# A change to a kernel

A Trainium2 kernel in Tile for eight cores. Each change is traced through the code before it is run; then its result is given, and at the end why.

## The inputs

From the reference program:

~~~python
kernel_name = 'mk_early_fusion_d1_tok_img256_r4_fdeaf4'
~~~

The reference program's inputs, by name, type and shape, before any split over the cores:

~~~text
x: bfloat16 [8, 64, 128, 64]
txt: bfloat16 [8, 32, 64]
L0_tok_W: bfloat16 [64, 1152]
L0_attn_w_qkv: bfloat16 [192, 64]
L0_attn_w_proj: bfloat16 [64, 64]
L0_attn_b_proj: bfloat16 [64]
L0_ffn_gate_w: bfloat16 [64, 8]
L0_ffn_gate_b: bfloat16 [8]
L0_ffn_W1: bfloat16 [8, 64, 128]
L0_ffn_b1: bfloat16 [8, 128]
L0_ffn_W2: bfloat16 [8, 128, 64]
L0_ffn_b2: bfloat16 [8, 64]
~~~

## The kernel

This version passes the check below. Lines that stand in the diff are not repeated here, as marked.

~~~python
import numpy as np
import concourse.bass as bass
import concourse.tile as tile
from concourse import mybir
F32 = mybir.dt.float32
F16 = mybir.dt.float16
BF16 = mybir.dt.bfloat16
I32 = mybir.dt.int32
ALU = mybir.AluOpType
ACTF = mybir.ActivationFunctionType
# ... lines 11 to 16 stand in the diff
def kernel(tc, ins, outs):
    nc = tc.nc
    x, txt = ins["x"], ins["txt"]
    out = outs[0]
    p = np.arange(16)[None, :]
    f = np.arange(9)[:, None]
    ang = 2 * np.pi * f * p / 16
    dft_np = np.concatenate([np.cos(ang) / 4, -np.sin(ang) / 4], 0).astype(np.float16)
# ... lines 25 to 30 stand in the diff
    c_const = nc.inline_tensor(const_np, name="c_const")
    with (
        tc.sbuf_pool(name="const", bufs=1) as cp,
        tc.sbuf_pool(name="work", bufs=2) as wk,
        tc.sbuf_pool(name="pp", bufs=4) as ppool,
        tc.psum_pool(name="ps", bufs=2) as ps,
        tc.psum_pool(name="pm", bufs=3) as pm,
        tc.psum_pool(name="po", bufs=1) as po,
        tc.manual_schedule(engines={ENG.PE, ENG.Activation, ENG.DVE, ENG.SP}),
    ):
        eps = cp.tile([128, 1], F32, name="eps")
        nc.vector.memset(eps[:], 1e-5)
        warm = cp.tile([128, 1], F32, name="warm")
        nc.scalar.activation(warm[:], eps[:], ACTF.Sqrt)
        dft = cp.tile([18, 16], F16, name="dft")
        nc.sync.dma_start(out=dft[:], in_=c_dft[:, :])
        wf = cp.tile([18, 64, 64], BF16, name="wf")
        nc.sync.dma_start(out=wf[:], in_=ins["L0_tok_W"][:, :].rearrange("d (r c) -> r d c", r=18))
# ... lines 49 to 55 stand in the diff
        nc.gpsimd.dma_start(out=wqkv[:], in_=ins["L0_attn_w_qkv"][:, :].rearrange("(s r) c -> r s c", s=3))
        tx = cp.tile([32, 64], BF16, name="tx")
        nc.gpsimd.dma_start(out=tx[:], in_=txt[0])
        xs = cp.tile([128, 17, 4, 64], BF16, name="xs")
        xv = x[0].rearrange("c (n h j) v -> h c n (j v)", n=16, h=2, j=4)
        xsf = xs[:].rearrange("p n j v -> p n (j v)")
# ... lines 62 to 78 stand in the diff
        nc.sync.dma_start(out=b2[:], in_=ins["L0_ffn_b2"][:, :])
        wqT = cp.tile([64, 4, 32], BF16, name="wqT")
        wkT = cp.tile([64, 4, 32], BF16, name="wkT")
        nc.vector.memset(wqT[:], 0.0)
        nc.vector.memset(wkT[:], 0.0)
        vbd = cp.tile([128, 4, 17], F16, name="vbd")
        nc.vector.memset(vbd[:], 0.0)
        kbd = cp.tile([128, 4, 32], BF16, name="kbd")
        nc.vector.memset(kbd[:], 0.0)
        qbd = cp.tile([128, 4, 32], BF16, name="qbd")
        nc.vector.memset(qbd[:], 0.0)
        nmx = cp.tile([128, 1056], BF16, name="nmx")
        nc.vector.memset(nmx[:], 0.0)
        kone = cp.tile([128, 1], F32, name="kone")
# ... lines 93 to 100 stand in the diff
            nc.gpsimd.memset(vbd[32 * h:32 * h + 32, h, 16:17], 1.0)
        wvT = cp.tile([64, 64], BF16, name="wvT")
# ... lines 103 to 114 stand in the diff
        h_sb = cp.tile([128, 9, 64], F32, name="h_sb")
        h1 = cp.tile([128, 9, 64], F32, name="h1")
        obs = {
            0: cp.tile([128, 5, 64], BF16, name="ob0"),
# ... lines 119 to 125 stand in the diff
            P = src.shape[0]
            st = wk.tile([128, 4, 6], F32, name="st" + tag, tag="st")
            mv = wk.tile([128, 4, 2], F32, name="mv" + tag, tag="mv", bufs=4)
            for i in range(n):
                nc.vector.bn_stats(st[:P, i, :], src[:, i, :])
            for i in range(n):
                nc.vector.bn_aggr(mv[:P, i, :], st[:P, i, :])
            return mv
        def rstd_act(mv, P, n, tag):
            v = wk.tile([128, 4], F32, name="v" + tag, tag="v")
            y = wk.tile([128, 4], F32, name="y" + tag, tag="y", bufs=4)
            nc.scalar.activation(v[:P, :n], mv[:P, :n, 1], ACTF.Sqrt, bias=eps[:P])
            nc.vector.reciprocal(y[:P, :n], v[:P, :n])
            return y
        def rstd_dve(mv, P, n, tag):
            v = wk.tile([128, 4], F32, name="v" + tag, tag="v")
            y = wk.tile([128, 4], F32, name="y" + tag, tag="y", bufs=4)
            t = wk.tile([128, 4], F32, name="t" + tag, tag="t")
            ti = wk.tile([128, 4], I32, name="ti" + tag, tag="ti")
            nc.vector.tensor_scalar(v[:P, :n], mv[:P, :n, 1], 1e-5, None, op0=ALU.add)
            nc.vector.tensor_scalar(ti[:P, :n], v[:P, :n].bitcast(I32), 1, None, op0=ALU.logical_shift_right)
            nc.vector.tensor_scalar(y[:P, :n].bitcast(I32), ti[:P, :n], -1.0, float(0x5F3759DF), op0=ALU.mult, op1=ALU.add)
            for _ in range(2):
                nc.vector.tensor_tensor(t[:P, :n], y[:P, :n], y[:P, :n], op=ALU.mult)
                nc.vector.scalar_tensor_tensor(t[:P, :n], t[:P, :n], -0.5, v[:P, :n], op0=ALU.mult, op1=ALU.mult)
                nc.vector.scalar_tensor_tensor(y[:P, :n], t[:P, :n], 1.5, y[:P, :n], op0=ALU.add, op1=ALU.mult)
            return y
        def apply(src, dst, mv, y, i0, n):
            P = src.shape[0]
            for i in range(n):
                d, sr = dst[:, i], src[:, i, :]
                if len(d.shape) == 3:
                    sr = sr.unsqueeze(1).to_broadcast([P, 2, 64])
                nc.vector.tensor_scalar(d, sr, mv[:P, i0 + i, 0:1], y[:P, i0 + i:i0 + i + 1], op0=ALU.subtract, op1=ALU.mult)
        def transposes(src, n, tag):
            P = src.shape[0]
            tp = misc([64, 512], F16, "tp" + tag)
# ... lines 163 to 183 stand in the diff
        nc.vector.tensor_scalar(wqT[:, :, 1:17], wt[:, 0, :].rearrange("p (h d) -> p h d", h=4), 0.25, None, op0=ALU.mult)
        nc.vector.tensor_copy(wkT[:, :, 1:17], wt[:, 1, :].rearrange("p (h d) -> p h d", h=4))
        wq2 = wqT[:].rearrange("p h d -> p (h d)")
        wk2 = wkT[:].rearrange("p h d -> p (h d)")
        gr = misc([64, 2, 64], F32, "gr")
        for i, w in enumerate((wqT, wkT)):
            wd = cp.tile([64, 64], BF16, name=f"wd{i}")
            nc.gpsimd.tensor_copy(wd[:].rearrange("p (h d) -> p h d", h=4), w[:, :, 1:17])
            nc.tensor.matmul(gr[:, i, :], lhsT=wd[:], rhs=wd[:], start=True, stop=True)
        nc.vector.tensor_copy(wvT[:], wt[:, 2, :])
        nc.vector.tensor_copy(h_sb[0:32, 8, :], tx[:])
# ... lines 195 to 211 stand in the diff
        rs = cp.tile([64, 1], F32, name="rs")
        nc.vector.tensor_reduce(rs[:], gk[:], axis=AX.X, op=ALU.add)
        hself = cp.tile([64, 4], F32, name="hself")
        nc.gpsimd.tensor_copy(hself[:], hsel)
# ... lines 216 to 239 stand in the diff
            kB = cp.tile([128, 1056], BF16, name="kB")
            hc = cp.tile([128, 2, 64], F32, name="hcB")
# ... lines 242 to 248 stand in the diff
                apply(hc[:], hb[:], mv, y, 0, 2)
                tp = transposes(hb[:], 2, f"B{c}")
                nc.vector.tensor_copy(hnB[:, 256 * c:256 * c + 256], tp[:, 0:256])
            nc.vector.tensor_copy(hnB[:, 1024:1056], hnT[:, 1024:1056])
            for lo in (0, 352, 704):
                qk = ps.tile([128, 2, 512], F32, tag="s", name=f"qkB{lo}")
                nc.tensor.matmul(qk[:, 0, 0:352], lhsT=wq2, rhs=hnB[:, lo:lo + 352], start=True, stop=True)
                nc.tensor.matmul(qk[:, 1, 0:352], lhsT=wk2, rhs=hnB[:, lo:lo + 352], start=True, stop=True)
                nc.vector.tensor_copy(qB[:, lo:lo + 352], qk[:, 0, 0:352])
                nc.vector.tensor_copy(kB[:, lo:lo + 352], qk[:, 1, 0:352])
            nm = cp.tile([128, 4, 32], BF16, name="nmB")
            nc.vector.memset(nm[:], 0.0)
            ma = cp.tile([128, 2], F32, name="maB")
            for t in range(9):
                P = 32 if t == 8 else 128
                for h in range(4):
                    r = slice(32 * h, 32 * h + 32)
                    lq = qB[r, 128 * t:128 * t + P]
                    s = ps.tile([128, 2, 512], F32, tag="s", name=f"sB{t}_{h}")
                    for j in range(2):
                        nc.tensor.matmul(s[0:P, j, :], lhsT=lq, rhs=kB[r, 512 * j:512 * j + 512], start=True, stop=True)
                    s2 = misc([128, 32], F32, f"sxB{t}_{h}")
                    nc.tensor.matmul(s2[0:P], lhsT=lq, rhs=kB[r, 1024:1056], start=True, stop=True)
                    nc.vector.tensor_reduce(ma[0:P, 0:1], s[0:P].rearrange("p a b -> p (a b)"), axis=AX.X, op=ALU.max)
                    nc.vector.tensor_reduce(ma[0:P, 1:2], s2[0:P], axis=AX.X, op=ALU.max)
                    nc.vector.tensor_tensor(ma[0:P, 0:1], ma[0:P, 0:1], ma[0:P, 1:2], op=ALU.max)
                    nc.vector.tensor_scalar(nm[0:P, h, 0:1], ma[0:P, 0:1], -1.0, None, op0=ALU.mult)
                nt = misc([128, 128], BF16, f"ntB{t}")
                nc.tensor.transpose(nt[:, 0:P], nm[0:P].rearrange("p h d -> p (h d)"), identb[0:P, 0:P])
# ... lines 278 to 296 stand in the diff
                nc.tensor.matmul(vp[:, t, :], lhsT=hnT[:, 256 * c + 128 * t:256 * c + 128 * t + 128], rhs=wvT[:], start=True, stop=True)
            nc.vector.tensor_copy(va[:, 2 * c:2 * c + 2, :, 0:16], vp[:].rearrange("p t (h d) -> p t h d", h=4))
        kbd2 = kbd[:].rearrange("p h d -> p (h d)")
        qbd2 = qbd[:].rearrange("p h d -> p (h d)")
        def front_text():
            qk_t = misc([128, 128], F32, "qk_t")
            tcols = hnT[:, 1024:1056]
            nc.tensor.matmul(qk_t[:, 0:32], lhsT=wq2, rhs=tcols, start=True, stop=True)
            nc.tensor.matmul(qk_t[:, 32:64], lhsT=wk2, rhs=tcols, start=True, stop=True)
            for h in range(4):
                r = slice(32 * h, 32 * h + 32)
                nc.tensor.matmul(qk_t[r, 64:80], lhsT=tcols, rhs=wvT[:, 16 * h:16 * h + 16], start=True, stop=True)
            for h in range(4):
                r = slice(32 * h, 32 * h + 32)
                nc.vector.tensor_tensor(qbd[r, h, :], qk_t[r, 0:32], nmx[r, 1024:1056], op=ALU.add)
                nc.vector.tensor_scalar(kbd[r, h, :], qk_t[r, 32:64], kone[r], None, op0=ALU.add)
                nc.vector.tensor_copy(vbd[r, h, 0:16], qk_t[r, 64:80])
            wp = misc([64, 64], BF16, "wp")
            nc.tensor.transpose(wp[:], wpn[:], identb[0:64, 0:64])
# ... lines 316 to 333 stand in the diff
        COL = {0: 0, 2: 512, 3: 768, 1: 1024}
        o_ps = {}
        started = set()
        def av(c, idx, lhsT, rhs):
            if c not in o_ps:
                o_ps[c] = po.tile([128, 4, 4, 17], F32, tag="o", name=f"o{c}")
            nc.tensor.matmul(o_ps[c][idx], lhsT=lhsT, rhs=rhs, start=c not in started, stop=False, skip_group_check=True)
            started.add(c)
        class Unit:
            def __init__(self, c, qt, nq, kts, hp):
                self.a = (c, qt, nq, kts, hp)
            def S(self):
# ... lines 346 to 355 stand in the diff
                nc.scalar.activation(self.p[:], self.s[:], ACTF.Exp)
            def AV(self):
                c, qt, nq, kts, hp = self.a
                w = 128 * nq
                for j in range(2):
                    h = 2 * hp + j
                    for ki, kt in enumerate(kts):
                        for t in range(nq):
                            av(c, np.s_[:, qt + t - T0[c], h, :], self.p[:, j, w * ki + 128 * t:w * ki + 128 * t + 128], va[:, kt, h, :])
        class TextKeys:
            def __init__(self, c):
                self.c = c
            def S(self):
                c = self.c
                w = 128 * NT[c]
                self.s = ps.tile([128, 512], F32, tag="s", name=f"sx{c}")
                nc.tensor.matmul(self.s[:, 0:w], lhsT=kbd2, rhs=q_sb[:, COL[c]:COL[c] + w], start=True, stop=True)
            def E(self):
                w = 128 * NT[self.c]
                self.p = ppool.tile([128, 512], BF16, tag="pt", name=f"px{self.c}")
                nc.scalar.activation(self.p[:, 0:w], self.s[:, 0:w], ACTF.Exp)
            def AV(self):
                for t in range(NT[self.c]):
                    av(self.c, np.s_[:, t, :, :], self.p[:, 128 * t:128 * t + 128], vbd[:])
        class TextQueries:
            def S(self):
                self.s = ps.tile([128, 8, 128], F32, tag="s", name="st")
                for kt in range(8):
                    nc.tensor.matmul(self.s[:, kt, :], lhsT=k_sb[:, 128 * kt:128 * kt + 128], rhs=qbd2, start=True, stop=True)
                self.s2 = misc([128, 128], F32, "stt")
                nc.tensor.matmul(self.s2[:], lhsT=kbd2, rhs=qbd2, start=True, stop=True)
            def E(self):
                self.p = ppool.tile([128, 8, 128], BF16, tag="pt", name="ptx")
                nc.scalar.activation(self.p[:], self.s[:], ACTF.Exp)
                self.p2 = ppool.tile([128, 128], BF16, tag="ptt", name="ptt", bufs=1)
                nc.scalar.activation(self.p2[:], self.s2[:], ACTF.Exp)
            def AV(self):
                for h in range(4):
# ... lines 394 to 400 stand in the diff
            rc = wk.tile([128, 16], F32, name=f"rc{c}", tag="rc")
            ov = o[0:P, 0:n].rearrange("p t h d -> p (t h) d")
            nc.vector.reciprocal(rc[0:P, 0:4 * n], ov[:, :, 16])
            on = wk.tile([128, 4, 64], F16, name=f"on{c}", tag="on")
# ... lines 405 to 435 stand in the diff
            z = wk.tile([128, 4, 8], F32, name=f"z{c}", tag="z")
# ... lines 437 to 443 stand in the diff
            nc.vector.tensor_scalar(dn[0:P, 0:n], th[0:P, 0:n], -1.0, 1.0, op0=ALU.mult, op1=ALU.add)
            nc.vector.reciprocal(dn[0:P, 0:n], dn[0:P, 0:n])
            nc.vector.scalar_tensor_tensor(th[0:P, 0:n], th[0:P, 0:n], 1.0, dn[0:P, 0:n], op0=ALU.add, op1=ALU.mult)
            sm = wk.tile([128, 4], F32, name=f"sm{c}", tag="sm")
            nc.vector.tensor_reduce(sm[0:P, 0:n], th[0:P, 0:n], axis=AX.X, op=ALU.add)
            nc.vector.reciprocal(sm[0:P, 0:n], sm[0:P, 0:n])
            nc.vector.tensor_tensor(th[0:P, 0:n], th[0:P, 0:n], mk[0:P, 0:n], op=ALU.mult)
# ... lines 451 to 467 stand in the diff
            def up(self):
                P, c0 = self.P, COL[self.c] + self.P * self.t
                self.s = ps.tile([128, 2, 4, 128], F32, tag="s", name="m" + self.n)
                for e in range(8):
                    j = e % 2
                    nc.tensor.matmul(self.s[:, j, e // 2, 0:P], lhsT=w1c[64 * j:64 * j + 64, e, :], rhs=x2T[64 * j:64 * j + 64, c0:c0 + P], start=True, stop=True)
            def gelu(self):
                P = self.P
                self.hid = wk.tile([128, 2, 4, 128], BF16, name="hid" + self.n, tag="hid", bufs=5)
                nc.scalar.activation(self.hid[:, :, :, 0:P], self.s[:, :, :, 0:P], ACTF.Gelu)
            def down(self):
                P = self.P
                self.y = misc([128, 8, 64], F32, "y" + self.n)
                for e in range(8):
                    nc.tensor.matmul(self.y[0:P, e, :], lhsT=self.hid[:, e % 2, e // 2, 0:P], rhs=w2[:, e, :], start=True, stop=True)
            def scale(self):
# ... lines 484 to 498 stand in the diff
            F = 320 if c == 0 else 64 * n
            every = cp.tile([128, 8, F], BF16, name=f"every{c}")
            with tc.collective(replica_groups=[list(range(8))], shared_outs=[every[:]], sems=1) as cc:
# ... lines 502 to 510 stand in the diff
        for kts in ((0, 1),):
            units += [Unit(0, 0, 2, kts, 0), Unit(0, 0, 2, kts, 1), Unit(0, 2, 2, kts, 0), Unit(0, 2, 2, kts, 1)]
        for kt in range(2, 8):
# ... lines 514 to 537 stand in the diff
        front_v(0)
# ... lines 539 to 599 stand in the diff
~~~

## The check

Each version is built for the chip and then run in the instruction-level simulator with its race detector on. The run must end, and the outputs must be finite and agree with the reference within bounds. A version can fail by a data race, a semaphore race, a deadlock, NaN or inf, wrong values, a read of memory that it has not written, or a refusal by the build. The simulator fills memory that was never written with NaN and refuses most reads of bytes that still belong to an earlier tile. Tile gives a tile its slot at its first write; tiles of one tag take their slots in the order in which the code first writes them, while other ready work may be reordered; a deadlock over slots is found when the kernel is built.

## Change 1, to the kernel above

~~~diff
--- before.py
+++ after.py
@@ -11,6 +11,7 @@
 AX = mybir.AxisListType
 ENG = mybir.EngineType
 SAFE = (74.0 / 64.0) ** 2
+SHIFT = 0.125
 def input_shard_spec():
     m = ("core_a", "core_b", "hbm")
     return {"x": (m, None, None, None), "txt": (m, None, None)}
@@ -25,6 +26,7 @@
     const_np = np.zeros((128, 324), np.float16)
     const_np[:, 0:128] = np.eye(128)
     const_np[0:64, 128:192] = const_np[0:64, 192:256] = np.eye(64) - 1.0 / 64
+    const_np[64, 128:256] = 1.0 / (64 * SHIFT)
     const_np[0:64, 256:320] = np.kron(np.eye(4), np.ones((16, 16)))
     const_np[0:64, 320:324] = np.kron(np.eye(4), np.ones((16, 1)))
     c_dft = nc.inline_tensor(dft_np, name="c_dft")
@@ -49,7 +51,7 @@
         cst = cp.tile([128, 324], F16, name="cst")
         nc.gpsimd.dma_start(out=cst[:], in_=c_const[:, :])
         ident = cst[:, 0:128]
-        cen = cst[0:64, 128:256]
+        cen = cst[0:65, 128:256]
         hmask = cst[0:64, 256:320]
         hsel = cst[0:64, 320:324]
         wqkv = cp.tile([64, 3, 64], BF16, name="wqkv")
@@ -62,17 +64,15 @@
         for lo, hi in ((0, 5), (5, 9), (9, 16)):
             for h in range(2):
                 nc.sync.dma_start(out=xsf[64 * h:64 * h + 64, lo:hi], in_=xv[h][:, lo:hi])
-        w1r = cp.tile([64, 1024], BF16, name="w1r")
-        b1r = cp.tile([1, 1024], BF16, name="b1r")
-        nc.sync.dma_start(out=w1r[:].rearrange("k (e m) -> k e m", e=8), in_=ins["L0_ffn_W1"][:, :, :].rearrange("e k m -> k e m"))
-        nc.sync.dma_start(out=b1r[:].rearrange("k (e m) -> k e m", e=8), in_=ins["L0_ffn_b1"][:, :].unsqueeze(0))
+        w1r = cp.tile([65, 1032], BF16, name="w1r")
+        nc.sync.dma_start(out=w1r[0:64, 0:1024].rearrange("k (e m) -> k e m", e=8), in_=ins["L0_ffn_W1"][:, :, :].rearrange("e k m -> k e m"))
+        nc.sync.dma_start(out=w1r[64:65, 0:1024].rearrange("k (e m) -> k e m", e=8), in_=ins["L0_ffn_b1"][:, :].unsqueeze(0))
+        nc.sync.dma_start(out=w1r[0:64, 1024:1032], in_=ins["L0_ffn_gate_w"][:, :])
+        nc.sync.dma_start(out=w1r[64:65, 1024:1032], in_=ins["L0_ffn_gate_b"][:].unsqueeze(0))
         wpn = cp.tile([64, 64], BF16, name="wpn")
         nc.sync.dma_start(out=wpn[:], in_=ins["L0_attn_w_proj"][:, :])
         wpa = cp.tile([65, 64], BF16, name="wpa")
         nc.sync.dma_start(out=wpa[64:65, :], in_=ins["L0_attn_b_proj"][:].unsqueeze(0))
-        gwa = cp.tile([65, 8], BF16, name="gwa")
-        nc.sync.dma_start(out=gwa[0:64, :], in_=ins["L0_ffn_gate_w"][:, :])
-        nc.sync.dma_start(out=gwa[64:65, :], in_=ins["L0_ffn_gate_b"][:].unsqueeze(0))
         w2 = cp.tile([128, 8, 64], BF16, name="w2")
         nc.sync.dma_start(out=w2[:], in_=ins["L0_ffn_W2"][:, :, :].rearrange("e k m -> k e m"))
         b2 = cp.tile([8, 64], BF16, name="b2")
@@ -93,8 +93,8 @@
         nc.vector.memset(kone[:], 0.0)
         for h in range(4):
             nc.vector.memset(kone[32 * h:32 * h + 1, :], 1.0)
-        on64 = cp.tile([1, 128], BF16, name="on64")
-        nc.gpsimd.memset(on64[:], 1.0 / 64)
+        qm = cp.tile([128, 4, 1024], BF16, name="qm")
+        nc.vector.memset(qm[:], 0.0)
         va = cp.tile([128, 8, 4, 17], F16, name="va")
         nc.gpsimd.memset(va[:, :, :, 16:17], 1.0)
         for h in range(4):
@@ -103,12 +103,10 @@
         for h in range(2):
             nc.gpsimd.tensor_copy(xs[64 * h:64 * h + 64, 16], xs[64:128, 15, 3:4, :].to_broadcast([64, 4, 64]))
         oT = cp.tile([65, 1056], F16, name="oT")
-        nc.gpsimd.memset(oT[64:65, :], 1.0)
-        x2g = cp.tile([65, 1056], F16, name="x2g")
-        nc.gpsimd.memset(x2g[64:65, :], 1.0)
         identb = cp.tile([128, 128], BF16, name="identb")
         x2T = cp.tile([128, 1056], F16, name="x2T")
         w1c = cp.tile([128, 8, 128], F16, name="w1c")
+        gwc = cp.tile([64, 8], F16, name="gwc")
         hnT = cp.tile([64, 1056], F16, name="hnT")
         q_sb = cp.tile([128, 1024], BF16, name="q_sb")
         k_sb = cp.tile([128, 1024], BF16, name="k_sb")
@@ -119,7 +117,6 @@
             2: cp.tile([128, 2, 64], BF16, name="ob2"),
             3: cp.tile([128, 2, 64], BF16, name="ob3"),
         }
-        nc.gpsimd.memset(obs[0][:, 4, :], 0.0)
         def misc(shape, dt, name):
             return pm.tile(shape, dt, tag="m", name=name)
         def stats(src, n, tag):
@@ -163,21 +160,23 @@
             for i in range(n):
                 nc.tensor.transpose(tp[:, i * P:(i + 1) * P], src[:, i, :], ident[0:P, 0:P])
             return tp
-        M = cp.tile([128, 2, 4, 64], F16, name="M")
-        mp = misc([128, 32, 16], F32, "mp")
-        for dd in range(32):
-            nc.tensor.matmul(mp[:, dd, :], lhsT=wf[:, 2 * dd:2 * dd + 2, :].rearrange("r a c -> r (a c)"), rhs=dft[:], start=True, stop=True)
-        mpv = mp[:].rearrange("p d (b h j) -> p h d b j", b=2, h=2, j=4)
-        Mv = M[:].rearrange("p b j (d t) -> p t h d b j" if False else "p b j (d t) -> p t d b j", t=2)
+        M = cp.tile([128, 2, 2, 2, 4, 16], F16, name="M")
+        for g in range(2):
+            mp = misc([128, 16, 16], F32, f"mp{g}")
+            for dd in range(16):
+                d = 32 * g + 2 * dd
+                nc.tensor.matmul(mp[:, dd, :], lhsT=wf[:, d:d + 2, :].rearrange("r a c -> r (a c)"), rhs=dft[:], start=True, stop=True)
+            mpv = mp[:].rearrange("p d (b h j) -> p h b j d", b=2, h=2, j=4)
+            for d2 in range(2):
+                for h in range(2):
+                    src = mpv[64 * d2:64 * d2 + 64, h]
+                    dst = M[64 * h:64 * h + 64, g, d2]
+                    if g == 0:
+                        nc.vector.tensor_copy(dst, src)
+                    else:
+                        nc.scalar.copy(dst, src)
+        Mv = M[:].rearrange("p g t b j d -> p b j g d t")
         nc.vector.tensor_copy(identb[:], ident)
-        for h in range(2):
-            for d2 in range(2):
-                src = mpv[64 * d2:64 * d2 + 64, h]
-                dst = Mv[64 * h:64 * h + 64, d2]
-                if d2 == 0:
-                    nc.vector.tensor_copy(dst, src)
-                else:
-                    nc.scalar.copy(dst, src)
         wt = misc([64, 4, 64], BF16, "wt")
         for s in range(3):
             nc.tensor.transpose(wt[:, s, :], wqkv[:, s, :], identb[0:64, 0:64])
@@ -195,17 +194,17 @@
         mvt = stats(h_sb[0:32, 8:9, :], 1, "t")
         yt = rstd_act(mvt, 32, 1, "t")
         hnt = wk.tile([32, 1, 64], F16, name="hnt", tag="hnt")
-        def tokens(c, hp, i0):
-            for t in range(2):
-                for a in range(2):
-                    k = 0
-                    for b in range(2):
-                        for j in range(4):
-                            nc.tensor.matmul(hp[64 * a:64 * a + 64, i0 + t, :], lhsT=xs[:, 4 * c + 2 * a + t + b, j, :], rhs=M[:, b, j, :], start=(k == 0), stop=(k == 7))
-                            k += 1
+        def tokens(tiles, hp):
+            for t, i in enumerate(tiles):
+                k = 0
+                for b in range(2):
+                    for j in range(4):
+                        for a in range(2):
+                            n = 4 * a + i if i < 4 else 8 + 4 * ((i - 4) // 2) + 2 * a + i % 2
+                            nc.tensor.matmul(hp[64 * a:64 * a + 64, t, :], lhsT=xs[:, n + b, j, :], rhs=Mv[:, b, j], start=(k == 0), stop=(k == 7))
+                        k += 1
         hp01 = misc([128, 4, 64], F32, "hp01")
-        tokens(0, hp01, 0)
-        tokens(1, hp01, 2)
+        tokens(range(4), hp01)
         gk = cp.tile([64, 64], F32, name="gk")
         nc.vector.tensor_tensor(gk[:], gr[:, 1, :], hmask, op=ALU.mult)
         nc.vector.tensor_tensor(gk[:], gr[:, 0, :], gk[:], op=ALU.mult)
@@ -216,24 +215,26 @@
         apply(h_sb[0:32, 8:9, :], hnt[:], mvt, yt, 0, 1)
         fs = misc([1, 4], F32, "fs")
         nc.tensor.matmul(fs[:], lhsT=rs[:], rhs=hself[:], start=True, stop=True)
-        fm = cp.tile([1, 1], F32, name="fm")
-        nc.vector.tensor_reduce(fm[:], fs[:], axis=AX.X, op=ALU.max)
-        flag = cp.tile([1, 1], I32, name="flag")
-        nc.vector.tensor_scalar(flag[:], fm[:], SAFE, None, op0=ALU.is_gt)
-        unsafe = nc.values_load(flag[0:1, 0:1], engines=(ENG.PE, ENG.DVE), min_val=0, max_val=1)
         mv01 = stats(hp01[:], 4, "f01")
         nc.scalar.copy(h_sb[:, 0:4, :], hp01[:])
         y01 = rstd_act(mv01, 128, 4, "f01")
         nc.scalar.activation(warm[:], eps[:], ACTF.Exp)
         hn01 = wk.tile([128, 4, 64], F16, name="hn01", tag="hn")
         apply(hp01[:], hn01[:], mv01, y01, 0, 4)
+        fm = cp.tile([1, 1], F32, name="fm")
+        nc.vector.tensor_reduce(fm[:], fs[:], axis=AX.X, op=ALU.max)
+        flag = cp.tile([1, 1], I32, name="flag")
+        nc.vector.tensor_scalar(flag[:], fm[:], SAFE, None, op0=ALU.is_gt)
+        hp23 = misc([128, 4, 64], F32, "hp23")
+        tokens(range(4, 8), hp23)
+        nc.scalar.copy(h_sb[:, 4:8, :], hp23[:])
         we = ps.tile([128, 2, 512], F32, tag="s", name="we")
         for j in range(2):
-            nc.tensor.matmul(we[:, j, :], lhsT=cen, rhs=w1r[:, 512 * j:512 * j + 512], start=True, stop=False)
-            nc.tensor.matmul(we[:, j, :], lhsT=on64[:], rhs=b1r[:, 512 * j:512 * j + 512], start=False, stop=True)
+            nc.tensor.matmul(we[:, j, :], lhsT=cen, rhs=w1r[:, 512 * j:512 * j + 512], start=True, stop=True)
         nc.scalar.copy(w1c[:].rearrange("p e m -> p (e m)"), we[:].rearrange("p j m -> p (j m)"))
         tpt = transposes(hnt[:], 1, "t")
         nc.vector.tensor_copy(hnT[:, 1024:1056], tpt[:, 0:32])
+        unsafe = nc.values_load(flag[0:1, 0:1], engines=(ENG.PE, ENG.DVE), min_val=0, max_val=1)
         def row_maxima():
             hnB = cp.tile([64, 1056], F16, name="hnB")
             qB = cp.tile([128, 1056], BF16, name="qB")
@@ -242,7 +243,7 @@
             hb = cp.tile([128, 2, 64], F16, name="hbB")
             for c in range(4):
                 hp = misc([128, 2, 64], F32, f"hpB{c}")
-                tokens(c, hp, 0)
+                tokens((2 * c, 2 * c + 1), hp)
                 nc.vector.tensor_copy(hc[:], hp[:])
                 mv = stats(hc[:], 2, f"B{c}")
                 y = rstd_dve(mv, 128, 2, f"B{c}")
@@ -278,19 +279,28 @@
                 nc.vector.tensor_copy(nmx[:, 128 * t:128 * t + P], nt[:, 0:P])
         with tc.If(unsafe > 0):
             row_maxima()
+        nc.gpsimd.memset(oT[64:65, :], 1.0)
+        nc.gpsimd.memset(obs[0][:, 4, :], 0.0)
         def front_T(c, hn):
             tp = transposes(hn, 2, f"f{c}")
             nc.vector.tensor_copy(hnT[:, 256 * c:256 * c + 256], tp[:, 0:256])
-        def front_qk(c, act):
+        def front_qk(c, fast):
             cols = slice(256 * c, 256 * c + 256)
-            qk = misc([128, 2, 256], F32, f"qk{c}")
-            nc.tensor.matmul(qk[:, 0, :], lhsT=wq2, rhs=hnT[:, cols], start=True, stop=True)
-            nc.tensor.matmul(qk[:, 1, :], lhsT=wk2, rhs=hnT[:, cols], start=True, stop=True)
-            if act:
-                nc.scalar.activation(k_sb[:, cols], qk[:, 1, :], ACTF.Identity, bias=kone[:])
-            nc.vector.tensor_tensor(q_sb[:, cols], qk[:, 0, :], nmx[:, cols], op=ALU.add)
-            if not act:
-                nc.vector.tensor_scalar(k_sb[:, cols], qk[:, 1, :], kone[:], None, op0=ALU.add)
+            qp = misc([128, 256], F32, f"qp{c}")
+            nc.tensor.matmul(qp[:], lhsT=wq2, rhs=hnT[:, cols], start=True, stop=True)
+            kp = misc([128, 256], F32, f"kp{c}")
+            nc.tensor.matmul(kp[:], lhsT=wk2, rhs=hnT[:, cols], start=True, stop=True)
+            if fast:
+                nc.scalar.activation(k_sb[:, cols], kp[:], ACTF.Identity, bias=kone[:])
+                for h in range(2):
+                    r = slice(32 * h, 32 * h + 32)
+                    nc.vector.tensor_tensor(qm[r, h, cols], qp[r], nmx[r, cols], op=ALU.add)
+            else:
+                nc.vector.tensor_scalar(k_sb[:, cols], kp[:], kone[:], None, op0=ALU.add)
+            nc.vector.tensor_tensor(q_sb[:, cols], qp[:], nmx[:, cols], op=ALU.add)
+            for h in range(2 if fast else 0, 4):
+                r = slice(32 * h, 32 * h + 32)
+                nc.gpsimd.tensor_copy(qm[r, h, cols], q_sb[r, cols])
         def front_v(c):
             vp = misc([128, 2, 64], F32, f"vp{c}")
             for t in range(2):
@@ -316,18 +326,21 @@
             nc.vector.tensor_copy(wpa[0:64, :], wp[:])
         def gen_front23():
             mv = stats(h_sb[:, 4:8, :], 4, "f23")
-            yield
             y = rstd_dve(mv, 128, 4, "f23")
+            yield 1
             hn = wk.tile([128, 4, 64], F16, name="hn23", tag="hn")
             apply(h_sb[:, 4:8, :], hn[:], mv, y, 0, 4)
-            yield
+            yield 2
             for c in (2, 3):
                 front_T(c, hn[:, 2 * c - 4:2 * c - 2, :])
-                yield
+                yield 1
                 front_qk(c, False)
-                yield
                 front_v(c)
-                yield
+                yield 1
+            wg = misc([128, 8], F32, "wg")
+            nc.tensor.matmul(wg[:], lhsT=cen, rhs=w1r[:, 1024:1032], start=True, stop=True)
+            nc.vector.tensor_copy(gwc[:], wg[0:64, :])
+            yield 1
             front_text()
         T0 = {0: 0, 2: 4, 3: 6, 1: 8}
         NT = {0: 4, 2: 2, 3: 2, 1: 1}
@@ -346,10 +359,9 @@
                 c, qt, nq, kts, hp = self.a
                 w = 128 * nq
                 self.s = ps.tile([128, 2, 512], F32, tag="s", name=f"s{c}_{qt}_{kts[0]}_{hp}")
-                for j in range(2):
-                    r = slice(64 * hp + 32 * j, 64 * hp + 32 * j + 32)
-                    for ki, kt in enumerate(kts):
-                        nc.tensor.matmul(self.s[:, j, w * ki:w * ki + w], lhsT=k_sb[r, 128 * kt:128 * kt + 128], rhs=q_sb[r, 128 * qt:128 * qt + w], start=True, stop=True)
+                for ki, kt in enumerate(kts):
+                    for j in range(2):
+                        nc.tensor.matmul(self.s[:, j, w * ki:w * ki + w], lhsT=k_sb[:, 128 * kt:128 * kt + 128], rhs=qm[:, 2 * hp + j, 128 * qt:128 * qt + w], start=True, stop=True)
             def E(self):
                 c, qt, nq, kts, hp = self.a
                 self.p = ppool.tile([128, 2, 512], BF16, tag="pt", name=f"p{c}_{qt}_{kts[0]}_{hp}")
@@ -394,7 +406,7 @@
                     for kt in range(8):
                         av(1, np.s_[0:32, 0, h, :], self.p[:, kt, 32 * h:32 * h + 32], va[:, kt, h, :])
                     av(1, np.s_[0:32, 0, h, :], self.p2[:, 32 * h:32 * h + 32], vbd[:, h, :])
-        cws = {}
+        cws, cwTs, cwBs = {}, {}, {}
         def post(c):
             n, P, t0, col = NT[c], (32 if c == 1 else 128), T0[c], COL[c]
             o = o_ps[c]
@@ -405,31 +417,30 @@
             nc.vector.tensor_tensor(
                 on[0:P, 0:n].rearrange("p t (h d) -> p (t h) d", h=4), ov[:, :, 0:16],
                 rc[0:P, 0:4 * n].unsqueeze(2).to_broadcast([P, 4 * n, 16]), op=ALU.mult)
-            yield
+            yield 1
             tp = transposes(on[0:P, 0:n], n, f"o{c}")
             nc.vector.tensor_copy(oT[0:64, col:col + n * P], tp[:, 0:n * P])
-            yield
+            yield 1
             pj = misc([128, 4, 64], F32, f"pj{c}")
             for t in range(n):
                 nc.tensor.matmul(pj[0:P, t, :], lhsT=oT[:, col + P * t:col + P * t + P], rhs=wpa[:], start=True, stop=True)
             h1c = h1[0:P, t0:t0 + n, :]
             nc.vector.tensor_tensor(h1c, pj[0:P, 0:n, :], h_sb[0:P, t0:t0 + n, :], op=ALU.add)
             mv = stats(h1c, n, f"p{c}")
-            yield
+            yield 2
             y = rstd_dve(mv, P, n, f"p{c}")
-            yield
+            yield 2
             xn = wk.tile([128, 4, 2, 64], F16, name=f"xn{c}", tag="xn")
             apply(h1c, xn[0:P, 0:n], mv, y, 0, n)
-            yield
+            yield (2 if n == 4 else 1)
             tx2 = misc([128, 512], F16, f"tx{c}")
             for i in range(n):
                 nc.tensor.transpose(tx2[:, i * P:(i + 1) * P], xn[0:P, i].rearrange("p a d -> p (a d)"), ident[0:P, 0:P])
-            nc.vector.tensor_scalar(x2T[:, col:col + n * P], tx2[:, 0:n * P], 1.0, None, op0=ALU.add)
-            nc.vector.tensor_copy(x2g[0:64, col:col + n * P], tx2[0:64, 0:n * P])
-            yield
+            nc.vector.tensor_scalar(x2T[:, col:col + n * P], tx2[:, 0:n * P], SHIFT, None, op0=ALU.add)
+            yield 1
             g = misc([128, 4, 8], F32, f"g{c}")
             for t in range(n):
-                nc.tensor.matmul(g[0:P, t, :], lhsT=x2g[:, col + P * t:col + P * t + P], rhs=gwa[:], start=True, stop=True)
+                nc.tensor.matmul(g[0:P, t, :], lhsT=x2T[0:64, col + P * t:col + P * t + P], rhs=gwc[:], start=True, stop=True)
             m8 = wk.tile([128, 4, 8], F32, name=f"m8{c}", tag="m8")
             for t in range(n):
                 nc.vector.max(m8[0:P, t, :], g[0:P, t, :])
@@ -437,7 +448,7 @@
             nc.vector.tensor_tensor(z[0:P, 0:n], g[0:P, 0:n], m8[0:P, 0:n, 0:1].to_broadcast([P, n, 8]), op=ALU.subtract)
             mk = wk.tile([128, 4, 8], F32, name=f"mk{c}", tag="mk")
             nc.vector.tensor_tensor(mk[0:P, 0:n], g[0:P, 0:n], m8[0:P, 0:n, 1:2].to_broadcast([P, n, 8]), op=ALU.is_ge)
-            yield
+            yield 1
             th = wk.tile([128, 4, 8], F32, name=f"th{c}", tag="th")
             nc.scalar.activation(th[0:P, 0:n], z[0:P, 0:n], ACTF.Tanh, scale=0.5)
             dn = wk.tile([128, 4, 8], F32, name=f"dn{c}", tag="dn")
@@ -451,17 +462,20 @@
             cw = cp.tile([128, 4, 8], F16, name=f"cw{c}")
             nc.vector.tensor_tensor(cw[0:P, 0:n], th[0:P, 0:n], sm[0:P, 0:n].unsqueeze(2).to_broadcast([P, n, 8]), op=ALU.mult)
             cws[c] = cw
-            yield
+            yield 2
             ct = misc([8, 512], F16, f"ct{c}")
             for t in range(n):
                 nc.tensor.transpose(ct[:, P * t:P * t + P], cw[0:P, t, :], ident[0:P, 0:P])
-            cwT = wk.tile([8, 512], F16, name=f"cwT{c}", tag="cwT")
+            cwT = cp.tile([8, 512], F16, name=f"cwT{c}")
             nc.vector.tensor_copy(cwT[:, 0:n * P], ct[:, 0:n * P])
-            yield
-            bb = misc([128, 4, 64], F32, f"bb{c}")
-            for t in range(n):
-                nc.tensor.matmul(bb[0:P, t, :], lhsT=cwT[:, P * t:P * t + P], rhs=b2[:], start=True, stop=True)
-            nc.vector.tensor_tensor(h1c, bb[0:P, 0:n, :], h1c, op=ALU.add)
+            cwTs[c] = cwT
+            w = 32 if c == 1 else 256
+            if c < 2:
+                cd = nc.dram_tensor(f"cw_dram{c}", [8, w], F16)
+                nc.sync.dma_start(out=cd[:, :], in_=cwT[:, 0:w])
+                cwB = cp.tile([128, 8, w], F16, name=f"cwB{c}")
+                nc.sync.dma_start(out=cwB[:], in_=cd[:, :].unsqueeze(0).to_broadcast([128, 8, w]))
+                cwBs[c] = cwB
         class Moe:
             def __init__(self, c, t):
                 self.c, self.t, self.P, self.n = c, t, (32 if c == 1 else 128), f"{c}_{t}"
@@ -484,15 +498,31 @@
                 P = self.P
                 self.ys = wk.tile([128, 8, 64], BF16, name="ys" + self.n, tag="ys", bufs=3)
                 nc.vector.tensor_tensor(self.ys[0:P], self.y[0:P], cws[self.c][0:P, self.t, :].unsqueeze(2).to_broadcast([P, 8, 64]), op=ALU.mult)
+            def start_acc(self):
+                P = self.P
+                self.a = misc([128, 64], F32, "acc" + self.n)
+                nc.tensor.matmul(self.a[0:P], lhsT=cwTs[self.c][:, P * self.t:P * self.t + P], rhs=b2[:], start=True, stop=False)
             def acc(self):
                 P = self.P
-                self.a = misc([128, 64], F32, "acc" + self.n)
+                self.start_acc()
                 for e in range(8):
-                    nc.tensor.matmul(self.a[0:P], lhsT=identb[0:P, 0:P], rhs=self.ys[0:P, e, :], start=(e == 0), stop=(e == 7))
+                    nc.tensor.matmul(self.a[0:P], lhsT=identb[0:P, 0:P], rhs=self.ys[0:P, e, :], start=False, stop=(e == 7))
+            def pool_scale(self):
+                P = self.P
+                self.hs = wk.tile([128, 2, 4, 128], BF16, name="hs" + self.n, tag="hs", bufs=2)
+                cw = cwBs[self.c][:, :, P * self.t:P * self.t + P].rearrange("p (m j) q -> p j m q", j=2)
+                for j in range(2):
+                    nc.gpsimd.tensor_tensor(self.hs[:, j, :, 0:P], self.hid[:, j, :, 0:P], cw[:, j], op=ALU.mult)
+            def direct(self):
+                P = self.P
+                self.start_acc()
+                for e in range(8):
+                    nc.tensor.matmul(self.a[0:P], lhsT=self.hs[:, e % 2, e // 2, 0:P], rhs=w2[:, e, :], start=False, stop=(e == 7))
             def fin(self):
                 P, c, t = self.P, self.c, self.t
                 ob = obs[0][0:P, 4, :] if c == 1 else obs[c][:, t, :]
                 nc.vector.tensor_tensor(ob, self.a[0:P], h1[0:P, T0[c] + t, :], op=ALU.add)
+        ov0 = out[:, 0:1024, :].rearrange("r (v s a t) d -> s a v r (t d)", v=64, s=2, a=2, t=4)
         ovr = out[:, 0:1024, :].rearrange("r (v q a t) d -> q a v r (t d)", v=64, q=4, a=2, t=2)
         def ship(c):
             n = NT[c]
@@ -502,9 +532,9 @@
                 (recv,) = cc.sems
                 inc = cc.remote_dma_broadcast_einops(every[:], obs[c][:].rearrange("p t d -> p (t d)"), remote_sem=recv, repeat="R p f -> S p R f")
                 cc.wait_inc(recv, inc, acquire=[every[:]])
-            for q in range(n // 2):
-                for a in range(2):
-                    nc.sync.dma_start(out=ovr[T0[c] // 2 + q][a], in_=every[64 * a:64 * a + 64, :, 128 * q:128 * q + 128])
+            for a in range(2):
+                dst = ov0[0][a] if c == 0 else ovr[c][a]
+                nc.sync.dma_start(out=dst, in_=every[64 * a:64 * a + 64, :, 0:64 * n])
             if c == 0:
                 nc.sync.dma_start(out=out[:, 1024:1056, :].rearrange("r p d -> p r d"), in_=every[0:32, :, 256:320])
         units = []
@@ -514,24 +544,30 @@
             units += [Unit(0, 0, 4, (kt,), 0), Unit(0, 0, 4, (kt,), 1)]
         units += [TextKeys(0)]
         e0 = len(units)
+        units += [TextQueries()]
+        e1 = len(units)
         units += [Unit(2, 4, 2, (0, 1), 0), Unit(2, 4, 2, (0, 1), 1), TextKeys(2)]
         for k in range(2, 8, 2):
             units += [Unit(2, 4, 2, (k, k + 1), 0), Unit(2, 4, 2, (k, k + 1), 1)]
         e2 = len(units)
-        units += [TextQueries()]
-        e1 = len(units)
         units += [Unit(3, 6, 2, (0, 1), 0), Unit(3, 6, 2, (0, 1), 1), TextKeys(3)]
         for k in range(2, 8, 2):
             units += [Unit(3, 6, 2, (k, k + 1), 0), Unit(3, 6, 2, (k, k + 1), 1)]
+        fill = []
+        def advance():
+            for e in list(fill):
+                e[1] -= 1
+                if e[1] <= 0:
+                    w = next(e[0], None)
+                    if w is None:
+                        fill.remove(e)
+                    else:
+                        e[1] = w
         front_T(0, hn01[:, 0:2, :])
         front_T(1, hn01[:, 2:4, :])
         front_qk(0, True)
         units[0].S()
-        front_qk(1, False)
-        hp23 = misc([128, 4, 64], F32, "hp23")
-        tokens(2, hp23, 0)
-        tokens(3, hp23, 2)
-        nc.vector.tensor_copy(h_sb[:, 4:8, :], hp23[:])
+        front_qk(1, True)
         units[0].E()
         units[1].S()
         units[1].E()
@@ -539,61 +575,90 @@
         front_v(1)
         units[0].AV()
         units[2].S()
-        fill = [gen_front23()]
+        fill.append([gen_front23(), 0])
         nu = len(units)
         for u in range(2, nu):
             if u + 1 < nu:
                 units[u + 1].S()
             units[u].E()
             units[u - 1].AV()
-            if u == e0:
-                fill.append(post(0))
-            if u == e2:
-                fill.append(post(2))
-            if u == e1:
-                fill.append(post(1))
-            for g in list(fill):
-                if next(g, StopIteration) is StopIteration:
-                    fill.remove(g)
+            for c, e in ((0, e0), (1, e1), (2, e2)):
+                if u == e:
+                    fill.append([post(c), 0])
+            advance()
         A = [Moe(1, 0)] + [Moe(0, t) for t in range(4)] + [Moe(2, 0), Moe(2, 1)]
         B = [Moe(3, 0), Moe(3, 1)]
-        A[0].up()
+        ab = A + B
+        p3 = post(3)
+        ab[0].up()
         units[-1].AV()
-        A[1].up()
+        ab[1].up()
+        next(p3)
+        advance()
+        ab[0].gelu()
+        ab[0].pool_scale()
+        next(p3)
+        advance()
+        ab[1].gelu()
+        ab[1].pool_scale()
+        ab[2].up()
+        next(p3)
+        advance()
+        ab[0].direct()
+        ab[0].fin()
+        ab[2].gelu()
+        ab[2].pool_scale()
+        ab[3].up()
+        next(p3)
+        advance()
+        ab[3].gelu()
+        ab[4].up()
+        ab[3].down()
+        ab[3].scale()
+        next(p3)
+        advance()
+        ab[4].gelu()
+        ab[5].up()
+        ab[4].down()
+        ab[4].scale()
+        next(p3)
         while fill:
-            for g in list(fill):
-                if next(g, StopIteration) is StopIteration:
-                    fill.remove(g)
-        p3 = post(3)
-        next(p3)
-        all_ = A + B
-        na = len(A)
-        for i in range(na):
-            A[i].gelu()
-            if i < 7:
-                next(p3)
-            A[i].down()
-            if i + 2 < na + 2:
-                all_[i + 2].up()
-            A[i].scale()
-            if i > 0:
-                A[i - 1].acc()
-                A[i - 1].fin()
-            if i == 5:
-                ship(0)
-        A[-1].acc()
-        A[-1].fin()
-        ship(2)
-        for m in B:
-            m.gelu()
+            advance()
+        ab[5].gelu()
+        ab[6].up()
+        next(p3)
+        ab[3].acc()
+        ab[3].fin()
+        ab[5].down()
+        ab[5].scale()
+        ab[6].gelu()
+        ab[7].up()
+        ab[4].acc()
+        ab[4].fin()
+        ab[1].direct()
+        ab[1].fin()
+        next(p3)
+        ab[7].gelu()
+        ab[8].up()
+        ab[6].down()
+        ab[6].scale()
+        ab[5].acc()
+        ab[5].fin()
+        ab[2].direct()
+        ab[2].fin()
+        ship(0)
+        ab[8].gelu()
         for _ in p3:
             pass
-        B[0].down()
-        B[0].scale()
-        B[1].down()
-        B[1].scale()
-        B[0].acc()
-        B[0].fin()
-        B[1].acc()
-        B[1].fin()
+        ab[7].down()
+        ab[7].scale()
+        ab[6].acc()
+        ab[6].fin()
+        ship(2)
+        ab[8].down()
+        ab[8].scale()
+        ab[7].acc()
+        ab[7].fin()
+        ab[8].acc()
+        ab[8].fin()
         ship(3)
~~~

### Trace

**Step 1. Hunks in order.**
- `SHIFT = 0.125`; const row 64, columns 128:256, becomes 1/8; `cen` grows to 65 rows.
- `w1r` becomes [65, 1032] and absorbs `b1r` and `gwa`; `on64`, `x2g` go; `qm`, `gwc` arrive; the memsets of `oT` and `obs[0]` move below the If.
- `mp` splits into two PSUM tiles, `M` gets a new layout, `tokens` new block indices.
- `fm`, `flag`, `values_load` and `hp23` move; `we` loses its second matmul.
- `front_qk` uses two banks and fills `qm`; `gen_front23` and `post` yield counts; `wg` is added.
- `Unit.S` contracts over 128 rows with `qm`.
- `post` ends with a DRAM bounce, `cwB`; `bb` becomes `start_acc`; `pool_scale`, `direct` are new.
- `ov0`, `ship`, unit order and tail are rewritten.

**Step 2. Does the bias fold give b1 exactly once?** `we` = (I − 1/64)W1 + 0.125·b1 on every row. `x2T` holds xn + 0.125. The centred columns sum to zero, so the shift adds nothing there. The bias contributes 64·0.125·0.125·b1 = b1, and xn sums to zero. Closed by `1.0 / (64 * SHIFT)`. The gate follows the same algebra: `gwc` comes from `wg[0:64, :]`, and `x2T[0:64]` is the left operand. All 65 rows of `w1r` are written by DMA in both column ranges.

**Step 3. M layout.** For g=0, dd=0: d=0, and PSUM partition a·64+c holds feature a. `dst = M[64h.., g, d2]` is [64,2,4,16]; `src` is [64, b, j, d], the same shape. `Mv[:, b, j]` is ordered (g, d, t), so column 32g+2d+t is feature 32g+2dd+d2, as needed. The last, g=1, dd=15, d2=1, gives 63. As rhs it has three free dims (2,16,2) against an output row of 64. The element counts agree; the Trainium skill does not say how the builder compares such shapes, so some risk stays.

DVE reads `mp0` and ACT reads `mp1`, separate tiles in separate banks.

**Step 4. Token indices.** i=0: n = 0, 4; i=3: 3, 7; i=4: 8, 10; i=7: 13, 15, so n+b reaches 16, inside 17. `a` alternates within an open accumulation group in one bank. Could one start clear the other's bits? The outputs are partitions 0:64 and 64:128; the Trainium skill's PSUM page says that the zero region is the bank times the written quadrants, so the groups are independent. Output map: `ov0[0][a]` is token 16v + 4a + t, matching n=4a+i; `ovr[2][a]` is 8+2a+t and `ovr[3][a]` is 12+2a+t. Both match. `row_maxima` passes `(2 * c, 2 * c + 1)`, the same column order as `hnT`.

**Step 5. Slots of tag m around the If.** Order: mp0, mp1, wt, gr, hp01, fs, hp23, tpt, three slots. gr needs mp0's DVE copies; hp01 needs mp1's ACT copies; fs needs wt's copies; hp23 needs gr, read by the two `gk` operations; tpt needs hp01, whose last reader is `apply(hp01[:], ...)`. Every reader is emitted before the next owner, on ordered engines. `fm` reads fs before the branch. No cycle appears.

**Step 6. qm.** It is zeroed whole. Head h occupies only rows 32h..32h+31 of plane h, so a 128-row contraction with `k_sb` yields head h alone. Fast: heads 0, 1 from `qp` by DVE, heads 2, 3 by GpSimd from `q_sb`, which is SBUF and so legal. `range(2 if fast else 0, 4)` leaves no head out. Unit 2 reads columns 256:512, after `front_qk(1, True)`.

**Step 7. Generator schedule.** Sixteen units and TextKeys(0): e0=17, e1=18, e2=27, nu=36. front23 runs at u=2, 3, 5, 6, 7, 8, 9, 10. Key tile 4 is first read by S(8), emitted at u=7, with `front_qk(2)` at u=6. Key tile 6 is read by S(12) at u=11, with its keys at u=8. `wg` is at 9 and `front_text` at 10, before S(16) at u=15.

post(0) stages: 17, 18, 19, 21, 23, 25, 26, 27, 29. post(1): 18, 19, 20, 22, 24, 25, 26, 27, 29. post(2): 27, 28, 29, 31, 33, 34, 35, then the tail's first and third `advance()`. So `cwBs[0]` and `cwBs[1]` exist in Python at u=29, and `cwTs[2]` after the third.

**Step 8. The single o bank.** o1's first AV is AV(17) at u=18; o0 is read by post(0)'s first stage at u=17. o2 first appears in AV(18) at u=19, after post(1) at u=18. o3 first appears in AV(27) at u=28, after post(2) at u=27. The reordered units keep this safe.

**Step 9. Tail.** `up` alternates two s slots: up0 after E(34), up1 after E(35), up2 after gelu0, up3 after gelu1, up4 after gelu2, through up8 after gelu6. hs has two slots: the third `pool_scale` (ab[2]) follows `ab[0].direct()`. hid has five: gelu5 follows pool_scale 0, which reads hid0; gelu8 follows `ab[3].down()`, which reads hid3. ys has three: scale6 follows acc3, scale7 follows acc4, scale8 follows acc5.

p3 gives s6 before `ab[7].up()`, s8 before `ab[7].scale()`, and s9 before `ab[7].acc()`. ship(0) follows fins 0, 3, 4, 1, 2; ship(2) follows 5 and 6. All hold.

**Step 10. pool_scale and direct.** cw rearranged `"p (m j) q -> p j m q"` puts expert 2m+j at [j, m], the order of `hid[:, e % 2, e // 2]`. Both operands and the result are SBUF on GpSimd. Tile t of chunk 0 reads columns 0:128 and 128:256 of w=256; chunk 1 uses 32. `start_acc` opens with K=8 at partition 0, then K=128 or 32 adds with start False; all start at row 0, in one bank, and only the first clears bits.

**Step 11. The DRAM bounce.** `nc.sync.dma_start(out=cd[:, :], ...)` is followed by a read of `cd` on the same queue. The Trainium skill's DMA page says that a shared queue does not order a DMA that reads what an earlier one wrote; a completion wait is needed. Does Tile add it for a plain `nc.dram_tensor`? Tile generates the semaphores from recorded accesses, and both accesses name the same tensor `cd` over its whole extent, in write-then-read order. No printed line opts out of this, but none shows that non-pool DRAM tensors are tracked. It stays the main risk.

**Step 12. Space and numerics.** Growth is about 14 KiB from `qm`, `cwB`, `hs` and `cwT`, less `b1r` and `x2g`. The scaled hidden values are bf16, comparable to the `ys` rounding they replace.

**Step 13. Forecast.** No index, slot or emission order fails. The riskiest new access is the read of `cd`; its ordering rests on the dependency tracking of the pair of DMAs on one named tensor. Second is the three-dim rhs `Mv[:, b, j]`. The likely result is a pass; failing that, a data race on `cd`.

Verdict before the run: it passes the check (chance of passing: 75 in 100).

### Result

The version passed the check.

## Why change 1 passed

A near version deadlocked:

~~~text
concourse.bass_interp.DeadlockException: Deadlock detected!
Tile hpB0_447 (needed by I-441, BassTileConditionalBlock from kernel.py::279) is waiting for a slot of tag 'm' of pool 'pm' (bufs=3); only 1 of that tag's slots is held (by hp23_358), but this control-flow block can't start until as many are free as its body uses.
If the tiles on a line above must be live at the same time, raise bufs= for their tag or give some of them another tag.
Core 0, ins I-1056, InstMatmult from kernel.py::161 deadlocked waiting for instruction I-441, BassTileConditionalBlock from kernel.py::279 to start in instruction I-1056
[cut]
~~~

From that version to this one:

~~~diff
--- before.py
+++ after.py
@@ -228,4 +228,5 @@
         hp23 = misc([128, 4, 64], F32, "hp23")
         tokens(range(4, 8), hp23)
+        nc.scalar.copy(h_sb[:, 4:8, :], hp23[:])
         we = ps.tile([128, 2, 512], F32, tag="s", name="we")
         for j in range(2):
@@ -325,5 +326,4 @@
             nc.vector.tensor_copy(wpa[0:64, :], wp[:])
         def gen_front23():
-            nc.vector.tensor_copy(h_sb[:, 4:8, :], hp23[:])
             mv = stats(h_sb[:, 4:8, :], 4, "f23")
             y = rstd_dve(mv, 128, 4, "f23")
@@ -336,8 +336,6 @@
                 yield 1
                 front_qk(c, False)
+                front_v(c)
                 yield 1
-            front_v(2)
-            front_v(3)
-            yield 1
             wg = misc([128, 8], F32, "wg")
             nc.tensor.matmul(wg[:], lhsT=cen, rhs=w1r[:, 1024:1032], start=True, stop=True)
~~~

The likeliest break is the move of `hp23` ahead of `tc.If(unsafe > 0)`. `misc` gives it one of the three slots of tag `m` in `pm`. The body, `row_maxima()`, draws `hpB`, `tpB`, `sxB` and `ntB` tiles from that tag.

The rule comes from the message: a control-flow block cannot start until as many slots are free as its body uses. One held slot blocked it, so the body needs all three.

What keeps it right is `nc.scalar.copy(h_sb[:, 4:8, :], hp23[:])`, directly after `tokens(range(4, 8), hp23)`. It is the last read of `hp23`, so the slot can be released before the branch. The other earlier users also finish first: `fs` ends at `fm`, `hp01` at `apply`, and `tpt` at the `hnT` copy.

The near version read `hp23` only in `gen_front23`, called after the branch. The block waited for that slot while the slot waited for a read behind the block; the message names `hp23_358` as the sole holder. Before change 1 the copy also stood after the branch, but so did the first write of `hp23`, so nothing was held across it.

The trace in hindsight. Step 5 decided it, but only in part: it saw `fm` read `fs` before the branch and ordered the slot owners. It never asked whether all three slots are free when the If starts, and never quoted the `hp23` copy.

One detail is false: step 10 lists adds with K=32, but the only 32-row tile, `ab[0]`, goes through `direct`, whose adds have K=128, and `acc` runs only on 128-row tiles. Nothing turns on it. The unit indices, generator trips, tail slots and token indices recount correctly.

Steps 11 and 13 rank the `cd` read as the main risk, resting on a guess about dependency tracking. The pass settles for the checker that this read raised no race, and that the build accepts the three-dim rhs doubted in step 3. It settles nothing about the chip.

To carry over. When a PSUM tile's first write moves ahead of a Tile `If`, check that the tag still has as many free slots as the body uses, or else that the tile's last read moves ahead too.
